# A change to a kernel

A Trainium2 kernel in raw Bass. Each change is traced through the code before it is run; then its result is given, and at the end why.

## The inputs

From the reference program:

~~~python
kernel_name = 'mk_seq_postln_d1_jaxref_r8_b75b42'
~~~

The reference program's inputs, by name, type and shape:

~~~text
L0_attn_hidden_states: float32 [4, 1024, 256]
L0_attn_Wq: float32 [256, 2048]
L0_attn_Wk: float32 [256, 1024]
L0_attn_Wv: float32 [256, 1024]
L0_attn_Wg: float32 [256, 8]
L0_attn_Wc: float32 [2048, 256]
L0_attn_bc: float32 [256]
L0_ffn_gate_w: float32 [64, 256]
L0_ffn_w_gate: float32 [64, 176, 256]
L0_ffn_w_up: float32 [64, 176, 256]
L0_ffn_w_down: float32 [64, 256, 176]
L0_ffn_sh_gate: float32 [352, 256]
L0_ffn_sh_up: float32 [352, 256]
L0_ffn_sh_down: float32 [256, 352]
~~~

## The kernel

This version passes the check below. Parts that the changes do not touch are left out, as marked.

~~~python
from contextlib import ExitStack
import math
import concourse.bass as bass
from concourse import mybir
F32 = mybir.dt.float32
F32R = mybir.dt.float32r
BF16 = mybir.dt.bfloat16
I32 = mybir.dt.int32
U32 = mybir.dt.uint32
ALU = mybir.AluOpType
ACT = mybir.ActivationFunctionType
AX = mybir.AxisListType
P = 128
B, T, C = 4, 1024, 256
H, R, D = 8, 2, 128
E, F, FS, TOPK, CAP_FACTOR = 64, 176, 352, 6, 2
N = B * T
CC = C // P
TILES = T // P
GROUP = 2 * P
NG = T // GROUP
GATE_OFFSET = 6.906768
SCALE = 1.0 / D ** 0.5
NORM_EPS = 1e-6
LN_EPS = 1e-5
TOPK_EPS = 1e-20
CAP = CAP_FACTOR * ((N * TOPK + E - 1) // E)
CT = CAP // P
VH = D + 2
VW = VH + D
NOWHERE = 1 << 20
NEG = -1e30
FB = F - P
FBO = 64
GU = 2 * P + FBO + FB
KB = FBO + FB
WEIGHTS = CC * GU + 2 * C
MAIN = 512
MT = MAIN // P
ROW = C + E + 4
TOKEN_COL = C + E
NX = E + FS // F
TOKC = 512
OQ, OK, OV, OC = 0, CC * R * D, CC * (R + 1) * D, CC * (R + 2) * D
K_ID, K_TRI, K_STRICT, K_MASK, K_BASE, K_IOTA, K_END = 0, 128, 256, 384, 640, 704, 768
class Signal:
    def __init__(self, sem, step, software_dma=False):
        self.sem, self.step, self.count, self.software_dma = sem, step, 0, software_dma
class Queue:
    def __init__(self):
        self.items, self.reached = [], {}
    def put(self, issue, needs=(), tells=None):
        waits = []
        for sig, value in needs:
            if self.reached.get(sig, 0) < value:
                self.reached[sig] = value
                waits.append((sig.sem, value))
        if tells is not None:
            tells.count += tells.step
        self.items.append((waits, issue, tells))
        return [(tells, tells.count)] if tells is not None else []
    def begin_if(self):
        self.outer = (self.items, self.reached)
        self.items, self.reached = [], dict(self.reached)
    def end_if(self, needs, condition):
        body, (self.items, self.reached) = self.items, self.outer
        told = {}
        for waits, issue, tells in body:
            if tells is not None:
                told[tells] = told.get(tells, 0) + tells.step
        settled = [(sig.sem, value) for sig, value in needs]
        settled += [(sig.sem, sig.count - n) for sig, n in told.items()]
        finished = [(sig.sem, sig.count) for sig in told]
        def branch(eng):
            with eng.If(condition(eng)):
                Queue.run(eng, body)
                for sem, value in finished:
                    eng.wait_ge(sem, value)
            with eng.Else():
                for sig, n in told.items():
                    if sig.software_dma:
                        eng.inc_swdge_sem([sig.sem], [n])
                    else:
                        eng.sem_inc(sig.sem, n)
        self.items.append((settled, branch, None))
    @staticmethod
    def run(eng, items):
        for waits, issue, tells in items:
            for sem, value in waits:
                eng.wait_ge(sem, value)
            ins = issue(eng)
            if tells is not None:
                ins.then_inc(tells.sem, tells.step)
def f32(ap):
    return ap.bitcast(F32)
def build(nc, xT, x, wall, wg, gw, bc, wffn, table, out):
    slots = nc.dram_tensor("slots", [E * CAP, ROW], F32).ap()
    y_part = [nc.dram_tensor(f"y_part{i}", [N + CAP, C], F32).ap() for i in range(2)]
    x1_dram = nc.dram_tensor("x1_dram", [N, C], F32).ap()
    x1t_dram = nc.dram_tensor("x1t_dram", [2, P, CC, N], F32).ap()
    decay_dram = nc.dram_tensor("decay_dram", [B, H, T], F32).ap()
    with ExitStack() as ctx:
        def signal(name, step=1, software_dma=False):
            return Signal(ctx.enter_context(nc.semaphore(name)), step, software_dma)
        pe, act, dve, pool, sp = Queue(), Queue(), Queue(), Queue(), Queue()
        def sb(stack, name, shape, dt=F32):
            return stack.enter_context(nc.sbuf_tensor(name, shape, dt))
        bank = [ctx.enter_context(nc.psum_tensor(f"bank{i}", [P, 512], F32)) for i in range(8)]
# ... lines 109 to 117 left out
        acc = [sb(ctx, f"acc{i}", [P, TILES, C]) for i in range(2)]
        rows = sb(ctx, "rows", [P, TILES, ROW])
        x1t_hi = sb(ctx, "x1t_hi", [P, CC, GROUP], F32R)
        x1t_lo = sb(ctx, "x1t_lo", [P, CC, GROUP], F32R)
        stats = sb(ctx, "stats", [P, TILES, 6])
        mv = sb(ctx, "mv", [P, TILES, 2])
        std = sb(ctx, "std", [P, TILES])
        rstd = sb(ctx, "rstd", [P, TILES])
# ... lines 126 to 128 left out
        top_sum = sb(ctx, "top_sum", [P, TILES])
        top_rec = sb(ctx, "top_rec", [P, TILES])
        shifted = sb(ctx, "shifted", [P, TILES, E])
        scores = sb(ctx, "scores", [P, TILES, E])
# ... lines 133 to 135 left out
        onehot = sb(ctx, "onehot", [P, TILES // 4 * TOPK, E])
        chosen = sb(ctx, "chosen", [P, TILES, E])
        chosen_bf = sb(ctx, "chosen_bf", [P, TILES, E], BF16)
        counts = sb(ctx, "counts", [1, E], I32)
        taken = sb(ctx, "taken", [P, E])
        slot_of = sb(ctx, "slot_of", [P, TILES, E])
        over = shifted
        slot_f = sb(ctx, "slot_f", [P, TILES, TOPK])
        slot_u = sb(ctx, "slot_u", [P, TILES, TOPK], U32)
        s_const = signal("s_const", 16)
# ... lines 146 to 156 left out
        s_decay_out = signal("s_decay_out", 16)
# ... lines 158 to 168 left out
        s_rows_pool = signal("s_rows_pool")
        s_x1t_hi, s_x1t_lo = signal("s_x1t_hi"), signal("s_x1t_lo")
        s_x1_out = signal("s_x1_out", 16)
        s_x1t_out = signal("s_x1t_out", 16)
        s_route, s_route_act = signal("s_route"), signal("s_route_act")
        s_init = signal("s_init")
        s_slots0 = signal("s_slots0", 16)
        s_scatter = signal("s_scatter", 16)
        misc = {"next": 0, "free": [[], []]}
        put_off = []
        def catch_up():
            while put_off:
                put_off.pop(0)[1]()
        def take_misc():
            i = misc["next"]
            misc["next"] = 1 - i
            if any(j == i for j, _ in put_off):
                catch_up()
            return i, bank[6 + i], misc["free"][i]
        def three_passes(put_mm, a_hi, a_lo, b_hi, b_lo):
            put_mm(a_hi, b_hi)
            put_mm(a_hi, b_lo)
            put_mm(a_lo, b_hi)
        def product(dst, terms, needs, tells, first=True, last=True):
            mms = []
            for a_hi, a_lo, b_hi, b_lo in terms:
# ... lines 195 to 203 left out
        tok, x1_stored = {}, {}
        with ExitStack() as att:
# ... lines 206 to 427 left out
                    def run():
                        m, ps, free = take_misc()
                        cols = slice(r * D, (r + 1) * D)
                        mm = product(ps[:, :], [(hi[which][:, c, cols], lo[which][:, c, cols],
                                                 xt_hi[:, c, tc * 512:(tc + 1) * 512],
                                                 xt_lo[:, c, tc * 512:(tc + 1) * 512]) for c in range(CC)],
                                     free + tok["w", n] + tok["xt"], s_misc)
                        dst = [(q[i][:, r, tc * 512:(tc + 1) * 512] if which == 0 else k[i][:, tc * 512:(tc + 1) * 512])
                               for q, k in ((q_hi, k_hi), (q_lo, k_lo))]
                        split(ps, m, mm, dst[0], dst[1], ps[:, :], ("qk", n, tc))
# ... lines 438 to 599 left out
            def route(b):
                i = b % 2
                st = {}
                L, Q = s_ln, s_route
                def layer_norm():
                    for j in range(TILES):
                        dve.put(lambda e, j=j: e.bn_stats(stats[:, j, :], acc[i][:, j, :]), tok["acc", b], L)
                        if j % 2:
                            yield
# ... lines 609 to 615 left out
                    for j in range(TILES):
                        t = dve.put(lambda e, j=j: e.tensor_scalar(rows[:, j, 0:C], acc[i][:, j, :], mv[:, j, 0:1],
                                                                   rstd[:, j:j + 1], ALU.subtract, ALU.mult),
                                    t + tok.get("rows_read", []), L)
                        if j % 2:
                            yield
                    st["x1"] = tok["ln", b] = t
                    sp.put(lambda e: e.dma_start(x1_dram[b * T:(b + 1) * T, :].rearrange("(j p) c -> p j c", p=P),
                                                 rows[:, :, 0:C]), t, s_x1_out)
                    x1_stored[b] = [(s_x1_out, s_x1_out.count), (s_x1t_out, s_x1t_out.count + 16 * 2 * NG)]
                    st["token"] = pool.put(lambda e: e.iota(rows[:, :, TOKEN_COL].bitcast(I32), pattern=[[P, TILES]],
                                                            base=b * T, channel_multiplier=1),
                                           tok.get("rows_read", []), s_rows_pool)
                def turn_x1():
                    for k in range(NG):
                        st["pair"] = turn_x1_group(k)
                        yield
                        logit_group(k, st["pair"])
                        yield
# ... lines 635 to 654 left out
                def logit_group(k, pair):
# ... lines 656 to 667 left out
                    st["logit"] = t
                def logits():
                    lg = shifted[:, :, :]
                    mm = st["logit"]
# ... lines 672 to 680 left out
                    yield
                def top():
                    t = st["t"]
                    for j in range(TILES):
# ... lines 685 to 705 left out
                    st["t"] = dve.put(lambda e: e.tensor_copy(chosen_bf[:, :, :], chosen[:, :, :]), t, Q)
                def count():
                    m, ps, free = take_misc()
                    before = ps[:, :].rearrange("p (j e) -> p j e", e=E)
# ... lines 710 to 730 left out
                    t = dve.put(lambda e: e.tensor_tensor(
                        slot_of[:, :, :], slot_of[:, :, :],
                        tab[:, K_BASE:K_BASE + E].unsqueeze(1).to_broadcast([P, TILES, E]), ALU.add), t, Q)
                    st["t"] = dve.put(lambda e: e.tensor_tensor(slot_of[:, :, :], slot_of[:, :, :], over[:, :, :],
                                                                ALU.add), t, Q)
                def slot_numbers():
                    t = st["t"]
                    q4 = TILES // 4
                    iota = tab[:, K_IOTA:K_IOTA + E].unsqueeze(1).to_broadcast([P, q4 * TOPK, E])
                    for q in range(4):
# ... lines 741 to 745 left out
                        for jj in range(q4):
                            t2 = dve.put(lambda e, j=q * q4 + jj, jj=jj: e.tensor_tensor(
                                onehot[:, jj * TOPK:(jj + 1) * TOPK, :], onehot[:, jj * TOPK:(jj + 1) * TOPK, :],
                                slot_of[:, j:j + 1, :].to_broadcast([P, TOPK, E]), ALU.mult), t, Q)
                        t = dve.put(lambda e, js=js: e.tensor_reduce(
                            slot_f[:, js, :].rearrange("p j k -> p (j k)"), onehot[:, :, :], AX.X, ALU.add), t2, Q)
                        yield
                    st["slot"] = dve.put(lambda e: e.tensor_copy(slot_u[:, :, :], slot_f[:, :, :]),
                                         t + tok.get("rows_read", []), Q)
                    t = dve.put(lambda e: e.tensor_tensor(scores[:, :, :], scores[:, :, :], chosen[:, :, :], ALU.mult),
                                (), Q)
                    t = dve.put(lambda e: e.tensor_reduce(top_sum[:, :], scores[:, :, :], AX.X, ALU.add), t, Q)
                    t = dve.put(lambda e: e.tensor_scalar(top_sum[:, :], top_sum[:, :], TOPK_EPS, None, ALU.add), t, Q)
                    t = dve.put(lambda e: e.reciprocal(top_rec[:, :], top_sum[:, :]), t, Q)
                    st["w"] = dve.put(lambda e: e.tensor_tensor(
                        rows[:, :, C:C + E], scores[:, :, :], top_rec[:, :].unsqueeze(2).to_broadcast([P, TILES, E]),
                        ALU.mult), t + tok.get("rows_read", []), Q)
                def scatter(j):
                    for k in range(TOPK):
                        t = pool.put(lambda e, k=k: e.indirect_dma_start(
                            out=slots, out_offset=bass.IndirectOffsetOnAxis(ap=slot_u[:, j, k:k + 1], axis=0),
                            in_=rows[:, j, :], in_offset=None, bounds_check=E * CAP - 1, oob_is_err=False),
                            st["slot"] + st["w"] + st["token"] + [(s_slots0, s_slots0.count)] + ones_ready, s_scatter)
                    tok["scatter"] = t
                    tok["rows_read"] = t + [(s_x1_out, s_x1_out.count)]
                for stage in (layer_norm, turn_x1, logits, top, count, slot_numbers):
                    yield from stage()
                    yield
                for j in range(TILES):
                    scatter(j)
                    yield
            AHEAD = 3
            UNITS = len(units) // (B * H)
            MUST_AT, BACKGROUND_AT = (0, 2, 5, 8, 10, 11, 12, 14, 15, 16), range(1, UNITS)
            GATE_STEPS = 5
            ARGS_AT = {4: 2, 12: 3, 15: NG, 18: NG + 1}
            PREPARE_AT = 17
            LOAD_AT = {8: 0, 13: 1, 16: 2, 19: 3}
            LATE = ((3, 2), (2, 2), (2, 6), (2, 2))
# ... lines 785 to 871 left out
            att_done = (tok["proj", B * H - 1] + [(s, s.count) for s in (
                s_acc, s_yt_hi, s_a_hi, s_a_lo, s_y, s_w_split, s_wc_split, s_mask_act, s_num, s_off, s_av, s_acc0,
                s_gate_act, s_gate_dve, s_qkv_lo, s_slots0, s_decay_out)])
        with ExitStack() as ffn:
            WS, XS, YS, HS = 4, 5, 3, 4
            w_raw_f = [sb(ffn, f"w_raw_f{i}", [P, WEIGHTS]) for i in range(2)]
            wf_hi = [sb(ffn, f"wf_hi{i}", [P, WEIGHTS], F32R) for i in range(WS)]
            wf_lo = [sb(ffn, f"wf_lo{i}", [P, WEIGHTS], F32R) for i in range(WS)]
            gate_up_w = lambda a: a[:, 0:CC * GU].rearrange("p (c f) -> p c f", c=CC)
            down_w = lambda a: a[:, CC * GU:].rearrange("p (k m) -> p k m", k=2)
            xr = [sb(ffn, f"xr{i}", [P, MT, ROW]) for i in range(XS)]
            xe_hi = [sb(ffn, f"xe_hi{i}", [P, CC, MAIN], F32R) for i in range(2)]
            xe_lo = [sb(ffn, f"xe_lo{i}", [P, CC, MAIN], F32R) for i in range(2)]
            silu_a = sb(ffn, "silu_a", [P, MAIN])
            silu_b = sb(ffn, "silu_b", [FB, MAIN])
            h_a = sb(ffn, "h_a", [P, MAIN])
            h_b = sb(ffn, "h_b", [FB, MAIN])
# ... lines 889 to 891 left out
            y_e = [sb(ffn, f"y_e{i}", [P, MT, C]) for i in range(YS)]
            c_raw = [signal(f"c_raw{i}", 16) for i in range(2)]
            c_zero, c_wh, c_wl = signal("c_zero"), signal("c_wh"), signal("c_wl")
            c_x = [signal(f"c_x{i}", 16) for i in range(2)]
            c_r = [signal(f"c_r{i}", 16) for i in range(XS)]
            c_xh, c_xl, c_t = signal("c_xh"), signal("c_xl"), signal("c_t")
            c_gu, c_silu, c_h, c_hh, c_hl, c_dn, c_y = (signal(k) for k in (
                "c_gu", "c_silu", "c_h", "c_hh", "c_hl", "c_dn", "c_y"))
            c_store = signal("c_store", 16)
            c_yd, c_count = signal("c_yd"), signal("c_count")
            c_add = [signal(f"c_add{i}", 16, software_dma=True) for i in range(2)]
            zero = att_done
            for i in range(HS):
                zero = pool.put(lambda e, i=i: e.memset(f32(hb[i][:, :]), 0.0), att_done, c_zero)
            use = {}
            job = {}
            slot_w = lambda x_id: x_id % WS if x_id < E else WS - 2 + x_id - E
            def weights_load(x_id):
                i = job["raw", x_id] = use["raw_n"] = (use.get("raw_n", -1) + 1) % 2
                job["raw_in", x_id] = sp.put(lambda e: e.dma_start(w_raw_f[i][:, :], wffn[x_id]),
                                             att_done + use.get(("raw", i), []), c_raw[i])
            def weights_split(x_id):
                i, w = job["raw", x_id], slot_w(x_id)
                free = use.get(("w_read", w), []) + att_done
                t = act.put(lambda e: e.activation(wf_hi[w][:, :], w_raw_f[i][:, :], ACT.Copy),
                            job["raw_in", x_id] + free, c_wh)
                def low():
                    use["raw", i] = use["w", w] = dve.put(lambda e: e.tensor_tensor(
                        wf_lo[w][:, :], w_raw_f[i][:, :], f32(wf_hi[w][:, :]), ALU.subtract), t + free, c_wl)
                return low
            gu_free = [[], []]
            def gate_up(k, w, x_hi, x_lo, width, ready):
                b0 = 3 * (k % 2)
                g_hi, g_lo = gate_up_w(wf_hi[w]), gate_up_w(wf_lo[w])
                mms = []
                for n, cols in enumerate((slice(0, P), slice(P, 2 * P), slice(2 * P, GU))):
                    m = cols.stop - cols.start
                    mms.append(product(bank[b0 + n][0:m, 0:width], [(g_hi[:, c, cols], g_lo[:, c, cols], x_hi[:, c, :],
                                                                     x_lo[:, c, :]) for c in range(CC)],
                                       ready + use["w", w] + gu_free[k % 2], c_gu))
                return mms
            def hidden(k, width, mms):
                b0, i = 3 * (k % 2), k % HS
                free = use.get(("h", i), [])
# ... lines 936 to 971 left out
            k = 0
            M = N // MAIN
            def shared_load(m):
                i, r = m % 2, m % XS
                ms = slice(m * MAIN, (m + 1) * MAIN)
                stores = x1_stored[m * MAIN // T]
                need = stores + use.get(("xe", i), []) + att_done
                sp.put(lambda e: e.dma_start(f32(xe_hi[i][:, :, :]), x1t_dram[0, :, :, ms]), need, c_x[i])
                job["x", m] = sp.put(lambda e: e.dma_start(f32(xe_lo[i][:, :, :]), x1t_dram[1, :, :, ms]), (), c_x[i])
                job["r", m] = sp.put(lambda e: e.dma_start(
                    xr[r][:, :, 0:C], x1_dram[ms, :].rearrange("(j p) c -> p j c", p=P)), use.get(("xr", r), []), c_r[r])
            def shared_up(m):
                nonlocal k
                i = m % 2
                job["k", m] = k
                for w in sh:
                    mms = gate_up(k, slot_w(w), xe_hi[i][:, :, :], xe_lo[i][:, :, :], MAIN, job["x", m])
                    for step in hidden(k, MAIN, mms):
                        pass
                    k += 1
                use["xe", i] = [(c_gu, c_gu.count)]
            def shared_down(m):
                r, y, k0 = m % XS, m % YS, job["k", m]
                steps = [(k0, slot_w(sh[0])), (k0 + 1, slot_w(sh[1]))]
                for pair in range(MAIN // GROUP):
                    q, ps, free = take_misc()
                    for jj in range(2):
                        mm = down(steps, (2 * pair + jj) * P, ps[:, jj * C:(jj + 1) * C],
                                  job["h", k0] + job["h", k0 + 1] + free, jj == 0)
                    t = dve.put(lambda e, ps=ps, pair=pair: e.tensor_tensor(
                        y_e[y][:, 2 * pair:2 * pair + 2, :], ps[:, :].rearrange("p (j c) -> p j c", c=C),
                        xr[r][:, 2 * pair:2 * pair + 2, 0:C], ALU.add),
                        mm + job["r", m] + use.get(("y", y), []) + att_done, c_yd)
                    misc["free"][q] = t
                for kk, w in steps:
                    use["h", kk % HS] = mm
                    use["w_read", w] = mm
                use["xr", r] = t
                use["y", y] = use["stored"] = sp.put(lambda e: e.dma_start(y_part[0][m * MAIN:(m + 1) * MAIN, :].rearrange(
                    "(j p) c -> p j c", p=P), y_e[y][:, :, :]), t, c_store)
            def expert_load(x_id, r, first, tiles):
                s0 = x_id * CAP + first * P
                job["xr", r] = sp.put(lambda e: e.dma_start(
                    xr[r][:, 0:tiles, :], slots[s0:s0 + tiles * P, :].rearrange("(j p) c -> p j c", p=P)),
                    tok["scatter"] + use.get(("xr", r), []), c_r[r])
            def expert_turn(r, i, tiles):
                for pair in range(tiles // 2):
                    q, ps, free = take_misc()
                    for jj in range(2):
                        for c in range(CC):
                            mm = pe.put(lambda e, jj=jj, c=c, ps=ps, pair=pair: e.transpose(
                                ps[:, c * GROUP + jj * P:c * GROUP + (jj + 1) * P],
                                xr[r][:, 2 * pair + jj, c * P:(c + 1) * P], ident),
                                job["xr", r] + free, c_t if (jj, c) == (1, CC - 1) else None)
                    src = ps[:, :].rearrange("p (c t) -> p c t", c=CC)
                    ts = slice(pair * GROUP, (pair + 1) * GROUP)
                    free = use.get(("xe", i), [])
                    t = act.put(lambda e, src=src, ts=ts: e.activation(xe_hi[i][:, :, ts], src, ACT.Copy), mm + free, c_xh)
                    t2 = dve.put(lambda e, src=src, ts=ts: e.tensor_tensor(xe_lo[i][:, :, ts], src, f32(xe_hi[i][:, :, ts]),
                                                                           ALU.subtract), mm + t + free, c_xl)
                    misc["free"][q] = t + t2
                job["xe", i] = t + t2
            def expert_down(x_id, kk, r, y, tiles):
                part = x_id % 2
                for j in range(tiles):
                    q, ps, free = take_misc()
                    mm = down([(kk, slot_w(x_id))], j * P, ps[:, 0:C], job["h", kk] + free, True)
                    t = act.put(lambda e, j=j, ps=ps: e.activation(y_e[y][:, j, :], ps[:, 0:C], ACT.Copy,
                                                                   scale=xr[r][:, j, C + x_id:C + x_id + 1]),
                                mm + use.get(("y", y), []), c_y)
                    misc["free"][q] = t
                    added = pool.put(lambda e, j=j: e.indirect_dma_start(
                        out=y_part[part], out_offset=bass.IndirectOffsetOnAxis(
                            ap=xr[r][:, j, TOKEN_COL:TOKEN_COL + 1].bitcast(U32), axis=0),
                        in_=y_e[y][:, j, :], in_offset=None, bounds_check=N + CAP - 1, oob_is_err=True,
                        compute_op=ALU.add), t + use["stored"] + use.get(("added", part), []), c_add[part])
                use["h", kk % HS] = mm
                use["w_read", slot_w(x_id)] = mm
                use["added", part] = use["y", y] = use["xr", r] = added
            for x_id in sh:
                weights_load(x_id)
            shared_load(0)
            shared_load(1)
            for x_id in sh:
                weights_split(x_id)()
            def route_some(count):
                for _ in range(count):
                    next(last_route, None)
            route_some(12)
            shared_up(0)
            for m in range(M):
                if m + 1 < M:
                    shared_up(m + 1)
                route_some(5)
                shared_down(m)
                route_some(4)
                if m + 2 < M:
                    shared_load(m + 2)
                if m < 2:
                    weights_load(m)
                if m in (2, 3):
                    weights_split(m - 2)()
            for step in last_route:
                pass
            counted = dve.put(lambda e: e.tensor_copy(counts[:, :], taken[0:1, :]), [(s_route, s_route.count)], c_count)
            for x_id in range(2):
                expert_load(x_id, x_id % XS, 0, MT)
            weights_load(2)
            expert_turn(0, 0, MT)
            step = {}
            for x_id in range(E):
# ... lines 1083 to 1097 left out
                if x_id + 2 < E:
                    split_lo()
                next(h_steps)
                if x_id:
                    expert_down(x_id - 1, k - 1, (x_id - 1) % XS, (x_id - 1) % YS, MT)
                next(h_steps)
                k += 1
            expert_down(E - 1, k - 1, (E - 1) % XS, (E - 1) % YS, MT)
            for x_id in range(E):
                for q in (pe, act, dve, pool, sp):
                    q.begin_if()
                weights_load(x_id)
                expert_load(x_id, 0, MT, CT - MT)
                weights_split(x_id)()
                expert_turn(0, 0, CT - MT)
                width = (CT - MT) * P
                mms = gate_up(k, slot_w(x_id), xe_hi[0][:, :, 0:width], xe_lo[0][:, :, 0:width], width, job["xe", 0])
                use["xe", 0] = mms[2]
                for step in hidden(k, width, mms):
                    pass
                expert_down(x_id, k, 0, 0, CT - MT)
                k += 1
                for q in (pe, act, dve, pool, sp):
                    q.end_if(counted, lambda e, x_id=x_id: e.value_load(counts[0:1, x_id:x_id + 1], min_val=0, max_val=N) > MAIN)
            DT = 4
            part1 = [sb(ffn, f"part1_{i}", [P, DT, C]) for i in range(2)]
            d_in = [signal(f"d_in{i}", 16) for i in range(2)]
            d_sum, d_dve, d_act = signal("d_sum"), signal("d_dve"), signal("d_act")
            d_out = signal("d_out", 16)
            all_added = use["added", 0] + use["added", 1]
            for n in range(N // (DT * P)):
                i = n % 2
                y = acc[i][:, 0:DT, :]
                ns = slice(n * DT * P, (n + 1) * DT * P)
                st_, mv_, sd, rs = (stats[:, i * DT:(i + 1) * DT, :], mv[:, i * DT:(i + 1) * DT, :],
                                    std[:, i * DT:(i + 1) * DT], rstd[:, i * DT:(i + 1) * DT])
                sp.put(lambda e, ns=ns, y=y: e.dma_start(y, y_part[0][ns, :].rearrange("(j p) c -> p j c", p=P)),
                       all_added + tok["ln", B - 1] + tok["ln", B - 2] + tok.get(("out", n - 2), []), d_in[i])
                got = sp.put(lambda e, ns=ns, i=i: e.dma_start(part1[i][:, :, :], y_part[1][ns, :].rearrange(
                    "(j p) c -> p j c", p=P)), tok.get(("sum", n - 2), []), d_in[i])
                t = tok["sum", n] = pool.put(lambda e, y=y, i=i: e.tensor_tensor(y, y, part1[i][:, :, :], ALU.add), got,
                                             d_sum)
                for j in range(DT):
                    dve.put(lambda e, j=j, y=y, st_=st_: e.bn_stats(st_[:, j, :], y[:, j, :]), t, d_dve)
                t = [(d_dve, d_dve.count)]
                for j in range(DT):
                    t2 = dve.put(lambda e, j=j, st_=st_, mv_=mv_: e.bn_aggr(mv_[:, j, :], st_[:, j, :]),
                                 t + tok.get(("norm", n - 2), []), d_dve)
                t = dve.put(lambda e, mv_=mv_, sd=sd: e.tensor_scalar(sd, mv_[:, :, 1], LN_EPS, None, ALU.add), t2, d_dve)
                t = act.put(lambda e, sd=sd: e.activation(sd, sd, ACT.Sqrt), t, d_act)
                t = dve.put(lambda e, sd=sd, rs=rs: e.reciprocal(rs, sd), t, d_dve)
                for j in range(DT):
                    t2 = dve.put(lambda e, j=j, y=y, mv_=mv_, rs=rs: e.tensor_scalar(
                        y[:, j, :], y[:, j, :], mv_[:, j, 0:1], rs[:, j:j + 1], ALU.subtract, ALU.mult), t, d_dve)
                tok["norm", n] = t2
                tok["out", n] = sp.put(lambda e, ns=ns, y=y: e.dma_start(out[ns, :].rearrange(
                    "(j p) c -> p j c", p=P), y), t2, d_out)
            for s in (d_out, c_store, s_x1_out, s_x1t_out, s_decay_out, s_slots0):
                sp.items.append(([(s.sem, s.count)], lambda e: None, None))
            for s in (s_scatter, *c_add):
                pool.items.append(([(s.sem, s.count)], lambda e: None, None))
        block = ctx.enter_context(nc.Block())
        block.sync(lambda e: Queue.run(e, sp.items))
        block.gpsimd(lambda e: Queue.run(e, pool.items))
# ... lines 1162 to 1174 left out
def kernel(**inputs):
# ... lines 1176 to 1178 left out
    get = lambda name: np.asarray(inputs[name])
# ... lines 1180 to 1204 left out
    aps = [nc.dram_tensor(k, v.shape, mybir.dt.from_np(v.dtype), kind="ExternalInput").ap() for k, v in arrays.items()]
    out = nc.dram_tensor("out_rows", (N, C), F32, kind="ExternalOutput").ap()
# ... lines 1207 to 1210 left out
~~~

## The check

Each version is built for the chip and then run in the instruction-level simulator with its race detector on. The run must end, and the outputs must be finite and agree with the reference within bounds. A version can fail by a data race, a semaphore race, a deadlock, NaN or inf, wrong values, a read of memory that it has not written, or a refusal by the build. The simulator fills memory that was never written with NaN and refuses most reads of bytes that still belong to an earlier tile. The race detector takes semaphore waits and drains, with what follows from them, as order. Queue order serves between TensorE's matmuls and transposes, except in the row-tile case below; on another engine it does not order a compute instruction's write after an earlier compute instruction's read, whatever the distance. It also counts as data races, when nothing orders them, two engines on one PSUM bank and 32-partition quadrant, reads included; two matmuls from different row tiles of one tiling mode into one bank and quadrant; and two Pool instructions in which different Q7 cores both read or both write the same 16 partitions, the cores being counted from each operand's start partition. A wait on an engine's compute instruction covers its earlier compute instructions. Most reads of SBUF or PSUM bytes last written under another tensor's name are refused, padding included.

## Change 1, to the kernel above

~~~diff
--- before.py
+++ after.py
@@ -37,6 +37,7 @@
 WEIGHTS = CC * GU + 2 * C
 MAIN = 512
 MT = MAIN // P
+OVER_GROUP = 8
 ROW = C + E + 4
 TOKEN_COL = C + E
 NX = E + FS // F
@@ -44,11 +45,13 @@
 OQ, OK, OV, OC = 0, CC * R * D, CC * (R + 1) * D, CC * (R + 2) * D
 K_ID, K_TRI, K_STRICT, K_MASK, K_BASE, K_IOTA, K_END = 0, 128, 256, 384, 640, 704, 768
 class Signal:
-    def __init__(self, sem, step, software_dma=False):
-        self.sem, self.step, self.count, self.software_dma = sem, step, 0, software_dma
+    def __init__(self, sem, step, once=False):
+        self.sem, self.step, self.count = sem, step, 0
+        self.once = once
 class Queue:
     def __init__(self):
         self.items, self.reached = [], {}
+        self.outer, self.told = [], {}
     def put(self, issue, needs=(), tells=None):
         waits = []
         for sig, value in needs:
@@ -57,20 +60,18 @@
                 waits.append((sig.sem, value))
         if tells is not None:
             tells.count += tells.step
+            self.told[tells] = self.told.get(tells, 0) + tells.step
         self.items.append((waits, issue, tells))
         return [(tells, tells.count)] if tells is not None else []
     def begin_if(self):
-        self.outer = (self.items, self.reached)
-        self.items, self.reached = [], dict(self.reached)
+        self.outer.append((self.items, self.reached, self.told))
+        self.items, self.reached, self.told = [], dict(self.reached), {}
     def end_if(self, needs, condition):
-        body, (self.items, self.reached) = self.items, self.outer
-        told = {}
-        for waits, issue, tells in body:
-            if tells is not None:
-                told[tells] = told.get(tells, 0) + tells.step
+        body, told = self.items, self.told
+        self.items, self.reached, self.told = self.outer.pop()
         settled = [(sig.sem, value) for sig, value in needs]
-        settled += [(sig.sem, sig.count - n) for sig, n in told.items()]
-        finished = [(sig.sem, sig.count) for sig in told]
+        settled += [(sig.sem, sig.count - n) for sig, n in told.items() if not sig.once]
+        finished = [(sig.sem, sig.count) for sig in told if not sig.once]
         def branch(eng):
             with eng.If(condition(eng)):
                 Queue.run(eng, body)
@@ -78,11 +79,11 @@
                     eng.wait_ge(sem, value)
             with eng.Else():
                 for sig, n in told.items():
-                    if sig.software_dma:
-                        eng.inc_swdge_sem([sig.sem], [n])
-                    else:
+                    if not sig.once:
                         eng.sem_inc(sig.sem, n)
         self.items.append((settled, branch, None))
+        for sig, n in told.items():
+            self.told[sig] = self.told.get(sig, 0) + n
     @staticmethod
     def run(eng, items):
         for waits, issue, tells in items:
@@ -100,8 +101,8 @@
     x1t_dram = nc.dram_tensor("x1t_dram", [2, P, CC, N], F32).ap()
     decay_dram = nc.dram_tensor("decay_dram", [B, H, T], F32).ap()
     with ExitStack() as ctx:
-        def signal(name, step=1, software_dma=False):
-            return Signal(ctx.enter_context(nc.semaphore(name)), step, software_dma)
+        def signal(name, step=1, once=False):
+            return Signal(ctx.enter_context(nc.semaphore(name)), step, once)
         pe, act, dve, pool, sp = Queue(), Queue(), Queue(), Queue(), Queue()
         def sb(stack, name, shape, dt=F32):
             return stack.enter_context(nc.sbuf_tensor(name, shape, dt))
@@ -137,6 +138,9 @@
         chosen = sb(ctx, "chosen", [P, TILES, E])
         chosen_bf = sb(ctx, "chosen_bf", [P, TILES, E], BF16)
         counts = sb(ctx, "counts", [1, E], I32)
+        most_f = sb(ctx, "most_f", [1, E // OVER_GROUP])
+        most = sb(ctx, "most", [1, E // OVER_GROUP], I32)
+        over_flag = sb(ctx, "over_flag", [1, 1])
         taken = sb(ctx, "taken", [P, E])
         slot_of = sb(ctx, "slot_of", [P, TILES, E])
         over = shifted
@@ -601,6 +605,7 @@
                 i = b % 2
                 st = {}
                 L, Q = s_ln, s_route
+                st["rows_free"] = tok.get("rows_read", [])
                 def layer_norm():
                     for j in range(TILES):
                         dve.put(lambda e, j=j: e.bn_stats(stats[:, j, :], acc[i][:, j, :]), tok["acc", b], L)
@@ -616,7 +621,7 @@
                     for j in range(TILES):
                         t = dve.put(lambda e, j=j: e.tensor_scalar(rows[:, j, 0:C], acc[i][:, j, :], mv[:, j, 0:1],
                                                                    rstd[:, j:j + 1], ALU.subtract, ALU.mult),
-                                    t + tok.get("rows_read", []), L)
+                                    t + st["rows_free"], L)
                         if j % 2:
                             yield
                     st["x1"] = tok["ln", b] = t
@@ -625,7 +630,7 @@
                     x1_stored[b] = [(s_x1_out, s_x1_out.count), (s_x1t_out, s_x1t_out.count + 16 * 2 * NG)]
                     st["token"] = pool.put(lambda e: e.iota(rows[:, :, TOKEN_COL].bitcast(I32), pattern=[[P, TILES]],
                                                             base=b * T, channel_multiplier=1),
-                                           tok.get("rows_read", []), s_rows_pool)
+                                           st["rows_free"], s_rows_pool)
                 def turn_x1():
                     for k in range(NG):
                         st["pair"] = turn_x1_group(k)
@@ -733,7 +738,17 @@
                         tab[:, K_BASE:K_BASE + E].unsqueeze(1).to_broadcast([P, TILES, E]), ALU.add), t, Q)
                     st["t"] = dve.put(lambda e: e.tensor_tensor(slot_of[:, :, :], slot_of[:, :, :], over[:, :, :],
                                                                 ALU.add), t, Q)
-                def slot_numbers():
+                def expert_weights():
+                    t = dve.put(lambda e: e.tensor_tensor(scores[:, :, :], scores[:, :, :], chosen[:, :, :], ALU.mult),
+                                st["t"], Q)
+                    t = dve.put(lambda e: e.tensor_reduce(top_sum[:, :], scores[:, :, :], AX.X, ALU.add), t, Q)
+                    t = dve.put(lambda e: e.tensor_scalar(top_sum[:, :], top_sum[:, :], TOPK_EPS, None, ALU.add), t, Q)
+                    t = dve.put(lambda e: e.reciprocal(top_rec[:, :], top_sum[:, :]), t, Q)
+                    yield
+                    st["w"] = dve.put(lambda e: e.tensor_tensor(
+                        rows[:, :, C:C + E], scores[:, :, :], top_rec[:, :].unsqueeze(2).to_broadcast([P, TILES, E]),
+                        ALU.mult), t + st["rows_free"], Q)
+                def dispatch():
                     t = st["t"]
                     q4 = TILES // 4
                     iota = tab[:, K_IOTA:K_IOTA + E].unsqueeze(1).to_broadcast([P, q4 * TOPK, E])
@@ -749,17 +764,11 @@
                                 slot_of[:, j:j + 1, :].to_broadcast([P, TOPK, E]), ALU.mult), t, Q)
                         t = dve.put(lambda e, js=js: e.tensor_reduce(
                             slot_f[:, js, :].rearrange("p j k -> p (j k)"), onehot[:, :, :], AX.X, ALU.add), t2, Q)
+                        st["slot"] = dve.put(lambda e, js=js: e.tensor_copy(slot_u[:, js, :], slot_f[:, js, :]),
+                                             t + st["rows_free"], Q)
+                        for jj in range(q4):
+                            scatter(q * q4 + jj)
                         yield
-                    st["slot"] = dve.put(lambda e: e.tensor_copy(slot_u[:, :, :], slot_f[:, :, :]),
-                                         t + tok.get("rows_read", []), Q)
-                    t = dve.put(lambda e: e.tensor_tensor(scores[:, :, :], scores[:, :, :], chosen[:, :, :], ALU.mult),
-                                (), Q)
-                    t = dve.put(lambda e: e.tensor_reduce(top_sum[:, :], scores[:, :, :], AX.X, ALU.add), t, Q)
-                    t = dve.put(lambda e: e.tensor_scalar(top_sum[:, :], top_sum[:, :], TOPK_EPS, None, ALU.add), t, Q)
-                    t = dve.put(lambda e: e.reciprocal(top_rec[:, :], top_sum[:, :]), t, Q)
-                    st["w"] = dve.put(lambda e: e.tensor_tensor(
-                        rows[:, :, C:C + E], scores[:, :, :], top_rec[:, :].unsqueeze(2).to_broadcast([P, TILES, E]),
-                        ALU.mult), t + tok.get("rows_read", []), Q)
                 def scatter(j):
                     for k in range(TOPK):
                         t = pool.put(lambda e, k=k: e.indirect_dma_start(
@@ -768,11 +777,8 @@
                             st["slot"] + st["w"] + st["token"] + [(s_slots0, s_slots0.count)] + ones_ready, s_scatter)
                     tok["scatter"] = t
                     tok["rows_read"] = t + [(s_x1_out, s_x1_out.count)]
-                for stage in (layer_norm, turn_x1, logits, top, count, slot_numbers):
+                for stage in (layer_norm, turn_x1, logits, top, expert_weights, count, dispatch):
                     yield from stage()
-                    yield
-                for j in range(TILES):
-                    scatter(j)
                     yield
             AHEAD = 3
             UNITS = len(units) // (B * H)
@@ -873,15 +879,15 @@
                 s_acc, s_yt_hi, s_a_hi, s_a_lo, s_y, s_w_split, s_wc_split, s_mask_act, s_num, s_off, s_av, s_acc0,
                 s_gate_act, s_gate_dve, s_qkv_lo, s_slots0, s_decay_out)])
         with ExitStack() as ffn:
-            WS, XS, YS, HS = 4, 5, 3, 4
+            WS, XS, YS, HS, XE = 4, 5, 3, 4, 4
             w_raw_f = [sb(ffn, f"w_raw_f{i}", [P, WEIGHTS]) for i in range(2)]
             wf_hi = [sb(ffn, f"wf_hi{i}", [P, WEIGHTS], F32R) for i in range(WS)]
             wf_lo = [sb(ffn, f"wf_lo{i}", [P, WEIGHTS], F32R) for i in range(WS)]
             gate_up_w = lambda a: a[:, 0:CC * GU].rearrange("p (c f) -> p c f", c=CC)
             down_w = lambda a: a[:, CC * GU:].rearrange("p (k m) -> p k m", k=2)
             xr = [sb(ffn, f"xr{i}", [P, MT, ROW]) for i in range(XS)]
-            xe_hi = [sb(ffn, f"xe_hi{i}", [P, CC, MAIN], F32R) for i in range(2)]
-            xe_lo = [sb(ffn, f"xe_lo{i}", [P, CC, MAIN], F32R) for i in range(2)]
+            xe_hi = [sb(ffn, f"xe_hi{i}", [P, CC, MAIN], F32R) for i in range(XE)]
+            xe_lo = [sb(ffn, f"xe_lo{i}", [P, CC, MAIN], F32R) for i in range(XE)]
             silu_a = sb(ffn, "silu_a", [P, MAIN])
             silu_b = sb(ffn, "silu_b", [FB, MAIN])
             h_a = sb(ffn, "h_a", [P, MAIN])
@@ -892,14 +898,15 @@
             y_e = [sb(ffn, f"y_e{i}", [P, MT, C]) for i in range(YS)]
             c_raw = [signal(f"c_raw{i}", 16) for i in range(2)]
             c_zero, c_wh, c_wl = signal("c_zero"), signal("c_wh"), signal("c_wl")
-            c_x = [signal(f"c_x{i}", 16) for i in range(2)]
+            c_x = [signal(f"c_x{i}", 16) for i in range(XE)]
             c_r = [signal(f"c_r{i}", 16) for i in range(XS)]
             c_xh, c_xl, c_t = signal("c_xh"), signal("c_xl"), signal("c_t")
             c_gu, c_silu, c_h, c_hh, c_hl, c_dn, c_y = (signal(k) for k in (
                 "c_gu", "c_silu", "c_h", "c_hh", "c_hl", "c_dn", "c_y"))
             c_store = signal("c_store", 16)
+            c_over = signal("c_over")
             c_yd, c_count = signal("c_yd"), signal("c_count")
-            c_add = [signal(f"c_add{i}", 16, software_dma=True) for i in range(2)]
+            c_add = [signal(f"c_add{i}", 16) for i in range(2)]
             zero = att_done
             for i in range(HS):
                 zero = pool.put(lambda e, i=i: e.memset(f32(hb[i][:, :]), 0.0), att_done, c_zero)
@@ -972,7 +979,7 @@
             k = 0
             M = N // MAIN
             def shared_load(m):
-                i, r = m % 2, m % XS
+                i, r = m % XE, m % XS
                 ms = slice(m * MAIN, (m + 1) * MAIN)
                 stores = x1_stored[m * MAIN // T]
                 need = stores + use.get(("xe", i), []) + att_done
@@ -982,7 +989,7 @@
                     xr[r][:, :, 0:C], x1_dram[ms, :].rearrange("(j p) c -> p j c", p=P)), use.get(("xr", r), []), c_r[r])
             def shared_up(m):
                 nonlocal k
-                i = m % 2
+                i = m % XE
                 job["k", m] = k
                 for w in sh:
                     mms = gate_up(k, slot_w(w), xe_hi[i][:, :, :], xe_lo[i][:, :, :], MAIN, job["x", m])
@@ -1031,7 +1038,7 @@
                                                                            ALU.subtract), mm + t + free, c_xl)
                     misc["free"][q] = t + t2
                 job["xe", i] = t + t2
-            def expert_down(x_id, kk, r, y, tiles):
+            def expert_down(x_id, kk, r, y, tiles, tells):
                 part = x_id % 2
                 for j in range(tiles):
                     q, ps, free = take_misc()
@@ -1044,20 +1051,20 @@
                         out=y_part[part], out_offset=bass.IndirectOffsetOnAxis(
                             ap=xr[r][:, j, TOKEN_COL:TOKEN_COL + 1].bitcast(U32), axis=0),
                         in_=y_e[y][:, j, :], in_offset=None, bounds_check=N + CAP - 1, oob_is_err=True,
-                        compute_op=ALU.add), t + use["stored"] + use.get(("added", part), []), c_add[part])
+                        compute_op=ALU.add), t + use["stored"] + use.get(("added", part), []), tells)
                 use["h", kk % HS] = mm
                 use["w_read", slot_w(x_id)] = mm
                 use["added", part] = use["y", y] = use["xr", r] = added
             for x_id in sh:
                 weights_load(x_id)
-            shared_load(0)
-            shared_load(1)
+            for m in range(XE):
+                shared_load(m)
             for x_id in sh:
                 weights_split(x_id)()
             def route_some(count):
                 for _ in range(count):
                     next(last_route, None)
-            route_some(12)
+            route_some(10)
             shared_up(0)
             for m in range(M):
                 if m + 1 < M:
@@ -1065,15 +1072,18 @@
                 route_some(5)
                 shared_down(m)
                 route_some(4)
-                if m + 2 < M:
-                    shared_load(m + 2)
+                if m + XE < M:
+                    shared_load(m + XE)
                 if m < 2:
                     weights_load(m)
                 if m in (2, 3):
                     weights_split(m - 2)()
             for step in last_route:
                 pass
-            counted = dve.put(lambda e: e.tensor_copy(counts[:, :], taken[0:1, :]), [(s_route, s_route.count)], c_count)
+            dve.put(lambda e: e.tensor_copy(counts[:, :], taken[0:1, :]), [(s_route, s_route.count)], c_count)
+            t = dve.put(lambda e: e.tensor_reduce(most_f[:, :], taken[0:1, :].rearrange("p (g x) -> p g x", x=OVER_GROUP),
+                                                  AX.X, ALU.max), (), c_count)
+            counted = dve.put(lambda e: e.tensor_copy(most[:, :], most_f[:, :]), t, c_count)
             for x_id in range(2):
                 expert_load(x_id, x_id % XS, 0, MT)
             weights_load(2)
@@ -1099,62 +1109,85 @@
                     split_lo()
                 next(h_steps)
                 if x_id:
-                    expert_down(x_id - 1, k - 1, (x_id - 1) % XS, (x_id - 1) % YS, MT)
+                    expert_down(x_id - 1, k - 1, (x_id - 1) % XS, (x_id - 1) % YS, MT,
+                                c_add[(x_id - 1) % 2])
                 next(h_steps)
                 k += 1
-            expert_down(E - 1, k - 1, (E - 1) % XS, (E - 1) % YS, MT)
+            expert_down(E - 1, k - 1, (E - 1) % XS, (E - 1) % YS, MT, c_add[(E - 1) % 2])
+            engines = (pe, act, dve, pool, sp)
+            over_added = [signal(f"over_added{x_id}", 16, once=True) for x_id in range(E)]
+            tiles = CT - MT
+            width = tiles * P
+            def over_main(ap):
+                return lambda e: e.value_load(ap, min_val=0, max_val=N) > MAIN
             for x_id in range(E):
-                for q in (pe, act, dve, pool, sp):
+                if x_id % OVER_GROUP == 0:
+                    for q in engines:
+                        q.begin_if()
+                for q in engines:
                     q.begin_if()
+                expert_load(x_id, 0, MT, tiles)
                 weights_load(x_id)
-                expert_load(x_id, 0, MT, CT - MT)
+                expert_turn(0, 0, tiles)
                 weights_split(x_id)()
-                expert_turn(0, 0, CT - MT)
-                width = (CT - MT) * P
                 mms = gate_up(k, slot_w(x_id), xe_hi[0][:, :, 0:width], xe_lo[0][:, :, 0:width], width, job["xe", 0])
                 use["xe", 0] = mms[2]
                 for step in hidden(k, width, mms):
                     pass
-                expert_down(x_id, k, 0, 0, CT - MT)
+                expert_down(x_id, k, 0, 0, tiles, over_added[x_id])
                 k += 1
-                for q in (pe, act, dve, pool, sp):
-                    q.end_if(counted, lambda e, x_id=x_id: e.value_load(counts[0:1, x_id:x_id + 1], min_val=0, max_val=N) > MAIN)
+                done = pool.put(lambda e: e.memset(over_flag[:, :], 0.0), use["added", x_id % 2], c_over)
+                use["added", 0] = use["added", 1] = use["y", 0] = use["xr", 0] = done
+                for q in engines:
+                    q.end_if((), over_main(counts[0:1, x_id:x_id + 1]))
+                if x_id % OVER_GROUP == OVER_GROUP - 1:
+                    g = x_id // OVER_GROUP
+                    for q in engines:
+                        q.end_if(counted, over_main(most[0:1, g:g + 1]))
             DT = 4
-            part1 = [sb(ffn, f"part1_{i}", [P, DT, C]) for i in range(2)]
-            d_in = [signal(f"d_in{i}", 16) for i in range(2)]
+            DS = 2 * TILES // DT
+            part1 = y_e
+            d_in = [signal(f"d_in{i}", 16) for i in range(DS)]
             d_sum, d_dve, d_act = signal("d_sum"), signal("d_dve"), signal("d_act")
             d_out = signal("d_out", 16)
             all_added = use["added", 0] + use["added", 1]
-            for n in range(N // (DT * P)):
-                i = n % 2
-                y = acc[i][:, 0:DT, :]
+            def y_norm(n):
+                i = n % DS
+                js = slice(i % 2 * DT, (i % 2 + 1) * DT)
+                y, p1 = acc[i // 2][:, js, :], part1[n % YS]
                 ns = slice(n * DT * P, (n + 1) * DT * P)
-                st_, mv_, sd, rs = (stats[:, i * DT:(i + 1) * DT, :], mv[:, i * DT:(i + 1) * DT, :],
-                                    std[:, i * DT:(i + 1) * DT], rstd[:, i * DT:(i + 1) * DT])
-                sp.put(lambda e, ns=ns, y=y: e.dma_start(y, y_part[0][ns, :].rearrange("(j p) c -> p j c", p=P)),
-                       all_added + tok["ln", B - 1] + tok["ln", B - 2] + tok.get(("out", n - 2), []), d_in[i])
-                got = sp.put(lambda e, ns=ns, i=i: e.dma_start(part1[i][:, :, :], y_part[1][ns, :].rearrange(
-                    "(j p) c -> p j c", p=P)), tok.get(("sum", n - 2), []), d_in[i])
-                t = tok["sum", n] = pool.put(lambda e, y=y, i=i: e.tensor_tensor(y, y, part1[i][:, :, :], ALU.add), got,
-                                             d_sum)
+                st_, mv_, sd, rs = stats[:, js, :], mv[:, js, :], std[:, js], rstd[:, js]
+                sp.put(lambda e: e.dma_start(y, y_part[0][ns, :].rearrange("(j p) c -> p j c", p=P)),
+                       all_added + tok["ln", B - 1] + tok["ln", B - 2] + tok.get(("out", n - DS), []), d_in[i])
+                got = sp.put(lambda e: e.dma_start(p1[:, :, :], y_part[1][ns, :].rearrange("(j p) c -> p j c", p=P)),
+                             tok.get(("sum", n - YS), []), d_in[i])
+                t = tok["sum", n] = pool.put(lambda e: e.tensor_tensor(y, y, p1[:, :, :], ALU.add), got, d_sum)
+                yield
                 for j in range(DT):
-                    dve.put(lambda e, j=j, y=y, st_=st_: e.bn_stats(st_[:, j, :], y[:, j, :]), t, d_dve)
+                    dve.put(lambda e, j=j: e.bn_stats(st_[:, j, :], y[:, j, :]), t, d_dve)
                 t = [(d_dve, d_dve.count)]
                 for j in range(DT):
-                    t2 = dve.put(lambda e, j=j, st_=st_, mv_=mv_: e.bn_aggr(mv_[:, j, :], st_[:, j, :]),
-                                 t + tok.get(("norm", n - 2), []), d_dve)
-                t = dve.put(lambda e, mv_=mv_, sd=sd: e.tensor_scalar(sd, mv_[:, :, 1], LN_EPS, None, ALU.add), t2, d_dve)
-                t = act.put(lambda e, sd=sd: e.activation(sd, sd, ACT.Sqrt), t, d_act)
-                t = dve.put(lambda e, sd=sd, rs=rs: e.reciprocal(rs, sd), t, d_dve)
+                    t2 = dve.put(lambda e, j=j: e.bn_aggr(mv_[:, j, :], st_[:, j, :]), t + tok.get(("norm", n - 2), []),
+                                 d_dve)
+                t = dve.put(lambda e: e.tensor_scalar(sd, mv_[:, :, 1], LN_EPS, None, ALU.add), t2, d_dve)
+                t = act.put(lambda e: e.activation(sd, sd, ACT.Sqrt), t, d_act)
+                yield
+                t = dve.put(lambda e: e.reciprocal(rs, sd), t, d_dve)
                 for j in range(DT):
-                    t2 = dve.put(lambda e, j=j, y=y, mv_=mv_, rs=rs: e.tensor_scalar(
-                        y[:, j, :], y[:, j, :], mv_[:, j, 0:1], rs[:, j:j + 1], ALU.subtract, ALU.mult), t, d_dve)
+                    t2 = dve.put(lambda e, j=j: e.tensor_scalar(y[:, j, :], y[:, j, :], mv_[:, j, 0:1], rs[:, j:j + 1],
+                                                                ALU.subtract, ALU.mult), t, d_dve)
                 tok["norm", n] = t2
-                tok["out", n] = sp.put(lambda e, ns=ns, y=y: e.dma_start(out[ns, :].rearrange(
-                    "(j p) c -> p j c", p=P), y), t2, d_out)
+                tok["out", n] = sp.put(lambda e: e.dma_start(out[ns, :].rearrange("(j p) c -> p j c", p=P), y), t2, d_out)
+                yield
+            n_steps = N // (DT * P)
+            in_flight = [y_norm(n) for n in range(n_steps)]
+            for n in range(n_steps + 3):
+                for lag in (0, 2, 3):
+                    if 0 <= n - lag < n_steps:
+                        next(in_flight[n - lag])
             for s in (d_out, c_store, s_x1_out, s_x1t_out, s_decay_out, s_slots0):
                 sp.items.append(([(s.sem, s.count)], lambda e: None, None))
-            for s in (s_scatter, *c_add):
+            for s in (s_scatter, *c_add, c_over):
                 pool.items.append(([(s.sem, s.count)], lambda e: None, None))
         block = ctx.enter_context(nc.Block())
         block.sync(lambda e: Queue.run(e, sp.items))
~~~

### Trace

1. Hunks in order.
 - Constants: `OVER_GROUP = 8`.
 - `Signal`: `once` replaces `software_dma`.
 - `Queue`: `outer` becomes a stack and `told` is kept per level. Once-signals are dropped from `settled`, `finished` and the Else increments, and inner `told` is added to the outer level.
 - New tiles `most_f`, `most` [1, 8] and `over_flag` [1, 1].
 - `route`: `st["rows_free"]` is captured at the start, `expert_weights` moves before `count`, and `dispatch` scatters per quarter.
 - FFN: `XE = 4` xe buffers and `c_x` signals, a new `c_over`, plain `c_add`. `expert_down` takes `tells`. Four shared loads come first and `route_some(10)` replaces 12.
 - `most` is computed on Vector.
 - Overflow: nested Ifs, 64 `over_added` signals, a Pool memset `done`.
 - Tail: `part1 = y_e`, four y slots, three-stage generators.

2. Queue nesting. At x_id = 0 each queue pushes twice; at x_id = 7 it pops twice. The inner pop restores the group's `reached`, so waits seen only inside a branch are not assumed outside it. `self.told[sig] = self.told.get(sig, 0) + n` passes the counts up, so the outer Else adds 8 to `c_over` for a skipped group, and the inner Else adds 1 for a skipped expert. The levels balance.

3. Once-signals. `over_added[x_id]` is incremented only in its own body and waited on only by the Pool memset in that body, so skipping it leaves no waiter stuck. That is 64 extra semaphores against the 256 on the core, of which some are reserved; the printed ones number well under 150, with some lines left out.

4. Reads of `counts` and `most`. The first copy has c_count 1; the reduce into `most_f` gives 2; the copy into `most` waits for 2 and gives 3. The reduce has `()` needs, but the Vector sequencer has already waited on `s_route` for `taken`. Every engine waits `counted`, which is 3, before `value_load(most)`, and the inner loads of `counts` come after that. Writers precede readers under the same names.

5. `expert_weights`. It needs `st["t"]` from `top`, whose last instruction follows the writes to `chosen`. It leaves `st["t"]` alone, so `count` still gets the same token. `scores` is now multiplied earlier; whether the omitted lines of `count` or of the one-hot build read it is not visible. Rows columns C..C+E are written after `st["rows_free"]`.

6. `dispatch`. For q = 0, `slot_u[:, 0:2, :]` is written, then tiles 0 and 1 are scattered with `st["slot"]` of that quarter; q = 3 does tiles 6 and 7. `scatter` changes `tok["rows_read"]` midway, which would make the next quarter's copy wait on its own scatter; the captured `rows_free` prevents that. The driver of the earlier routes is left out. `st["w"]` and `st["token"]` exist before the first scatter.

7. XE = 4. `shared_load(0..3)` uses xe[0..3], xr[0..3] and batches 0 and 1, which are finished routes. `shared_load(4)` follows `shared_up(0)`, so `use["xe", 0]` is set. `shared_load(6)` at m = 2 needs batch 3's transposed stores on the SP queue first; the route has had 10 + 3·9 = 37 steps by then, beyond the LayerNorm steps (about nine or ten) plus 8 for `turn_x1`. No circular wait on SP.

8. Space. xe grows by 4·4096 B, and the 2·4096 B of `part1` go: net about 8 KiB per partition. The printed FFN tiles come near 150 KiB and the context tiles near 45 KiB, but several allocation lines are left out, so the total cannot be formed.

9. Overflow bodies and `c_add`. Formerly the body's DMA told `c_add`, so `settled += [(sig.sem, sig.count - n) ...]` made Pool wait before each branch for all earlier adds of that part. Now the body's DMA tells `over_added[x_id]`, a once-signal excluded from `settled`. Pool's visible told signal is `c_over` alone. At the first group Pool therefore waits for `counted` and c_over ≥ 0 only. Is another wait on the final `c_add` values met on the skipped path?

10. The main loop's end: `expert_down(62)` issues four accumulating DMAs into `y_part[0]` on `c_add[0]`, and `expert_down(63)` four into `y_part[1]` on `c_add[1]`. Expert 62 waits for 60's adds and expert 63 for 61's; nothing in the main loop waits for 62 or 63.

11. After each body, `use["added", 0] = use["added", 1] = use["y", 0] = use["xr", 0] = done`, a `c_over` token. Take expert 0 at 512 tokens or fewer. Its body holds the waits on main's final c_add: the Pool adds wait for `c_add[0]`, and `use["y", 0]` (slot 63 % 3 = 0) makes ScalarE wait for `c_add[1]`. That body is skipped, and Pool's Else runs only `eng.sem_inc(c_over, 1)`, or the outer Else adds 8. From x_id = 1 on, the needs name `c_over` in place of `c_add`.

12. The tail: `all_added = use["added", 0] + use["added", 1]` is twice (c_over, 64). SP waits for that and the `tok["ln", ...]` tokens, then issues `dma_start(y, y_part[0][ns, :]...)` and the load of `y_part[1]`. Does SP hold the c_add order from elsewhere? Its last main-loop load of expert 63 into xr[3] waited on expert 58's add at most. Its branches' `settled` names its own load signals. `for s in (s_scatter, *c_add, c_over)` is a wait on Pool after everything, too late to order SP's reads.

13. Could Pool's queue order close it? The Trainium skill's DMA page says DMAs run asynchronously and only the full completion increment means data has landed; a later Pool semaphore increment or memset says nothing about an earlier SWDGE add. So expert 62's add to `y_part[0]` and SP's read of `y_part[0]` rows have no order between them, likewise expert 63 and `y_part[1]`.

14. A second pair from the same hole: `part1 = y_e`. For n = 0, 1, 2, `tok.get(("sum", n - YS), [])` is empty, so SP writes y_e[0], y_e[1], y_e[2] with only c_over behind it, while the adds of 63 and 62 may still read y_e[0] and y_e[2]. If a later expert overflows instead of expert 0, its ScalarE write of y_e[0] has the same gap against expert 63's add.

15. Remaining tail checks. acc slot n % 4 waits for `("out", n - 4)`, issued one trip earlier. `stats` for n is rewritten after `reciprocal` of n − 2 waited on the Sqrt that follows that step's `bn_aggr`. `mv` waits for `("norm", n - 2)`. Each `d_in[i]` serves one step at a time. These hold.

16. Weighing. The lost c_add order is closed only if expert 0 itself exceeds 512 tokens (the mean is 384), which depends on data not visible. The main-loop and route changes hold on the printed lines. The forecast is a data race between the last main-loop accumulating DMAs and the tail's loads of `y_part` and `y_e`.

Verdict before the run: it fails with a data race (chance of passing: 11 in 100).

### Result

The version failed with a semaphore race.

~~~text
SemaphoreRace: DVE (I-25383) waits for semaphore $173 c_store >= 80, which can be met by SP (I-680) (incremented it to 80) and also by SP (I-684) (incremented it to 112): on hardware the wait may pass after either.
~~~

## Trying a fix

The message's DVE wait for c_store at 80 fits `shared_down(7)`: `use["y", 1]` names store 4, the fifth. SP I-680 is that store; I-684, reaching 112, is store 6. Store 5 or 6 can supply increments while store 4 is unfinished. Formerly `shared_load(m + 2)` followed store m on SP, and its completion, needed before store m+1, likely ordered the stores. `shared_load(m + XE)` issues its last load at m = 3, so nothing after store 4 supplies that order. A repair can identify the store that frees each slot: one signal per `y_e` slot does, keeping the four buffers. Adds must then wait for all three signals. Steps 9 to 14 found the other loss: skipped bodies hide the final `c_add` waits. Unconditional group-branch needs can restore them.

~~~diff
--- before.py
+++ after.py
@@ -904,5 +904,5 @@
             c_gu, c_silu, c_h, c_hh, c_hl, c_dn, c_y = (signal(k) for k in (
                 "c_gu", "c_silu", "c_h", "c_hh", "c_hl", "c_dn", "c_y"))
-            c_store = signal("c_store", 16)
+            c_store = [signal(f"c_store{i}", 16) for i in range(YS)]
             c_over = signal("c_over")
             c_yd, c_count = signal("c_yd"), signal("c_count")
@@ -1015,6 +1015,7 @@
                     use["w_read", w] = mm
                 use["xr", r] = t
-                use["y", y] = use["stored"] = sp.put(lambda e: e.dma_start(y_part[0][m * MAIN:(m + 1) * MAIN, :].rearrange(
-                    "(j p) c -> p j c", p=P), y_e[y][:, :, :]), t, c_store)
+                use["y", y] = sp.put(lambda e: e.dma_start(y_part[0][m * MAIN:(m + 1) * MAIN, :].rearrange(
+                    "(j p) c -> p j c", p=P), y_e[y][:, :, :]), t, c_store[y])
+                use["stored"] = [(s, s.count) for s in c_store]
             def expert_load(x_id, r, first, tiles):
                 s0 = x_id * CAP + first * P
@@ -1116,4 +1117,5 @@
             expert_down(E - 1, k - 1, (E - 1) % XS, (E - 1) % YS, MT, c_add[(E - 1) % 2])
             engines = (pe, act, dve, pool, sp)
+            over_ready = counted + use["added", 0] + use["added", 1]
             over_added = [signal(f"over_added{x_id}", 16, once=True) for x_id in range(E)]
             tiles = CT - MT
@@ -1144,5 +1146,5 @@
                     g = x_id // OVER_GROUP
                     for q in engines:
-                        q.end_if(counted, over_main(most[0:1, g:g + 1]))
+                        q.end_if(over_ready, over_main(most[0:1, g:g + 1]))
             DT = 4
             DS = 2 * TILES // DT
@@ -1186,5 +1188,5 @@
                     if 0 <= n - lag < n_steps:
                         next(in_flight[n - lag])
-            for s in (d_out, c_store, s_x1_out, s_x1t_out, s_decay_out, s_slots0):
+            for s in (d_out, *c_store, s_x1_out, s_x1t_out, s_decay_out, s_slots0):
                 sp.items.append(([(s.sem, s.count)], lambda e: None, None))
             for s in (s_scatter, *c_add, c_over):
~~~

Stores m and m+3 share a signal, and DVE waits for the first before producing the second, so no uncounted store can meet that wait. Group branches now wait for the final adds on both paths, ordering overflow work and the tail loads. Two semaphores are added and no SBUF. Each awaited increment precedes its branch, so no cycle appears. The remaining risk is another order that the earlier loads supplied, or the tighter tail; a pass seems likelier. Chance of passing: 77 in 100.

The patched version passed the check.

The run confirms the patch as a whole in the simulator; it was not run on a chip. It cures the named race. The `over_ready` hunk was not run alone, so its need is not proven by a run. It gives up some overlap: all five engines, TensorE too, wait for the last main-loop adds before each group branch. Waits in the bodies' needs and in `all_added` would be an alternative. XE = 4 stays.

## Why change 1 failed

Two rules decide the case. By the Trainium skill's DMA page, only the full increment shows that data has landed, and two DMAs in flight must not share a semaphore that an intermediate wait uses. An increment that the wait does not count is safe when it is ordered after the wait or after the increments that it counts.

The run did not report the earlier intermediate waits, and the printed code has links that precede them: for m up to 3, `shared_load(m + 4)` is queued behind store m, and `shared_up(m + 4)` precedes `shared_down(m + 3)`, whose Vector write waits for store m. That these links are what the checker credited is likely.

A chip could be harmed, since the wait may pass early and `y_e[1]` be overwritten under the store. For the adds, a wait inside a skipped body orders nothing after the branch.

The trace in hindsight. Step 7 went wrong: it asked only about buffers and a "circular wait on SP", and no step visited `c_store`. It treated the move to `shared_load(m + XE)` as a matter of buffers and of when data arrives. Listing SP's stores and shared loads for m = 4 to 6 shows three stores with no load between them, on one semaphore, and `YS` = 3 puts a wait for the first at m = 7. Step 14 looked at `y_e`, but only in the tail and the overflow bodies. Step 16's claim that the main-loop changes hold on the printed lines is false for the same reason.

The `c_add` gap of steps 9 to 14 stands on the printed code, though no run reported it, as the check stopped on `c_store`. The patched version closes it with `over_ready`, a need of every group branch whether the body runs or not. Step 8's "near 150 KiB" is too high: the printed FFN tiles come to about 126 KiB per partition.

To carry over. When a change moves or drops DMA loads queued between stores that share one semaphore, check for each intermediate wait whether later stores can be in flight before it; the moved load may have been what ordered them.
